# A change to a kernel

A Trainium2 kernel in raw Bass for eight cores. Each change is traced through the code before it is run; then its result is given, and at the end why.

## The inputs

From the reference program:

~~~python
kernel_name = 'mk_sandwich_d1_jaxref_1024_862c37'
def setup_inputs(seed: int = 0):
    np.random.seed(seed)
    _w = jnp.asarray
    def _L0_attn_setup():
        import jax, jax.numpy as jnp
        import numpy as np
        B, T = (4, 4096)
        D_MODEL, N_HEADS = (1024, 16)
        N_SINKS, WINDOW = (4, 512)
        D_HEAD = D_MODEL // N_HEADS
        key = jax.random.key(seed)
        k1, k2, k3, k4, k5 = jax.random.split(key, 5)
        s = D_MODEL ** (-0.5)
        x = jax.random.normal(k1, (B, T, D_MODEL), dtype=jnp.float32)
        Wq = jax.random.normal(k2, (D_MODEL, D_MODEL), dtype=jnp.float32) * s
        Wk = jax.random.normal(k3, (D_MODEL, D_MODEL), dtype=jnp.float32) * s
        Wv = jax.random.normal(k4, (D_MODEL, D_MODEL), dtype=jnp.float32) * s
        Wo = jax.random.normal(k5, (D_MODEL, D_MODEL), dtype=jnp.float32) * s
        return {'x': x, 'Wq': Wq, 'Wk': Wk, 'Wv': Wv, 'Wo': Wo}
    _L0_attn_in = _L0_attn_setup()
    def _L0_ffn_setup():
        import jax, jax.numpy as jnp
        import numpy as np
        def _bitlinear(x, w_latent):
            scale = jax.lax.stop_gradient(jnp.clip(jnp.mean(jnp.abs(w_latent), axis=1, keepdims=True), 1e-05, None))
            tern = jnp.clip(jnp.round(w_latent / scale), -1.0, 1.0)
            w = w_latent + jax.lax.stop_gradient(tern - w_latent)
            return x @ (w * scale).T
        key = jax.random.key(seed)
        ks = jax.random.split(key, 6)
        dim, hidden, rank = (1024, 4096, 16)
        B, S = (4, 4096)
        x = jax.random.normal(ks[0], (B, S, dim), dtype=jnp.float32)
        w_fc = 0.02 * jax.random.normal(ks[1], (hidden, dim), dtype=jnp.float32)
        w_proj = 0.02 * jax.random.normal(ks[2], (dim, hidden), dtype=jnp.float32)
        u = 0.02 * jax.random.normal(ks[3], (hidden, rank), dtype=jnp.float32)
        v = 0.02 * jax.random.normal(ks[4], (rank, dim), dtype=jnp.float32)
        fast_b = jax.random.normal(ks[5], (rank, rank), dtype=jnp.float32)
        gate = jnp.float32(0.05)
        return {'x': x, 'fast_b': fast_b, 'w_fc': w_fc, 'w_proj': w_proj, 'u': u, 'v': v, 'gate': gate}
    _L0_ffn_in = _L0_ffn_setup()
    _d = {
        "L0_attn_x": _L0_attn_in["x"],
        "L0_attn_Wq": _L0_attn_in["Wq"],
        "L0_attn_Wk": _L0_attn_in["Wk"],
        "L0_attn_Wv": _L0_attn_in["Wv"],
        "L0_attn_Wo": _L0_attn_in["Wo"],
        "L0_ffn_fast_b": _L0_ffn_in["fast_b"],
        "L0_ffn_w_fc": _L0_ffn_in["w_fc"],
        "L0_ffn_w_proj": _L0_ffn_in["w_proj"],
        "L0_ffn_u": _L0_ffn_in["u"],
        "L0_ffn_v": _L0_ffn_in["v"],
        "L0_ffn_gate": _L0_ffn_in["gate"],
    }
    _x0 = _d["L0_attn_x"]
    _d["L0_attn_x"] = jax.random.normal(jax.random.fold_in(jax.random.key(seed), 1), (2, 16384, 1024), dtype=_x0.dtype)
    del _x0
    return _d
~~~

## The kernel

This version passes the check below. Parts that the changes do not touch are left out, as marked.

~~~python
import numpy as np
from contextlib import ExitStack
import concourse.bass as bass
import concourse.mybir as mybir
from concourse.bass_utils import run_bass_kernel_spmd
F32 = mybir.dt.float32
BF16 = mybir.dt.bfloat16
FP8 = mybir.dt.float8e4
AF = mybir.ActivationFunctionType
ALU = mybir.AluOpType
AX = mybir.AxisListType
B, T, D = 2, 16384, 1024
# ... lines 13 to 22 left out
TT = 512
NTILE = TOK // TT
NSUB = TT // 128
# ... lines 26 to 28 left out
HCN = HF // 128
# ... lines 30 to 65 left out
def fc_step(j, hc):
    return 15 * (j - 2) + hc // 4
def proj_step(j, k):
    return 15 * (j - 2) + 8 + k
NPROD = 7
SUM_AD, ONLY_A, SUM_AB, DIF_BD, ONLY_D, SUM_CD, DIF_CA = range(NPROD)
# ... lines 72 to 81 left out
STEP_AFTER = {2 * p + 1: p for p in range(NPROD)}
# ... lines 83 to 86 left out
def build_nc():
# ... lines 88 to 109 left out
    with ExitStack() as octx:
# ... lines 111 to 118 left out
        r2 = sbuf("r2", [128, HCN * TT], BF16)
        xnT = sbuf("xnT", [128, DCN * TT], BF16)
        xs = [sbuf(f"xs{i}", [128, D], F32) for i in range(2)]
        xn = [sbuf(f"xn{i}", [128, D], BF16) for i in range(2)]
        rpp = [sbuf(f"rpp{i}", [128, TT], F32) for i in range(2)]
# ... lines 124 to 139 left out
        with ExitStack() as rctx:
            r2b = rctx.enter_context(
                nc.sbuf_tensor("r2b", [128, HCN * TT], BF16))
# ... lines 143 to 190 left out
        fcb = [octx.enter_context(nc.psum_tensor(f"fcb{i}", [128, 512], F32))
               for i in range(3)]
        pjp = octx.enter_context(nc.psum_tensor("pjp", [128, 1024], F32))
        xp = octx.enter_context(nc.psum_tensor("xp", [128, 1024], F32))
        pt = octx.enter_context(nc.psum_tensor("pt", [128, 1024], BF16))
        pjb = [pjp[:, 0:512], pjp[:, 512:1024]]
        xh = [xp[:, 0:512], xp[:, 512:1024]]
        late = [pjb[0], pjb[1], pt[:].bitcast(F32)]
        held = [xh[0], xh[1], fcb[0][:], fcb[1][:]]
# ... lines 200 to 203 left out
        xnT3 = v3(xnT, TT)
# ... lines 205 to 211 left out
               for k in range(2)]
        xr = xy[0:2]
        yy = xy[2:4]
        ctxT3 = ctxT[:, 0:DCN * CN].rearrange("p (c t) -> p c t", t=CN)
        OT3 = OT[:, 0:DCN * NACT].rearrange("p (c t) -> p c t", t=NACT)
        crow = [lrow[:], wsl[1][:].bitcast(F32)]
        yA = ctxT[:, 0:2 * D].bitcast(F32)
        xA = ctxT[:, 2 * D:4 * D].bitcast(F32)
        xB = wsl[0][0:1, :].bitcast(F32)
        spj_pair = s_pj[:].bitcast(BF16).rearrange("p (c o) -> p c o", o=D)
        spj_even = s_pj[:].rearrange("p (c o e) -> p c e o", o=D, e=2)
        quarter = lambda ap: ap.rearrange("p (c o) -> p c o", o=512)
        ring = [quarter(s_pj[:, k * 2 * HF:(k + 1) * 2 * HF])
                for k in range(NRING)]
        xsl = s_pj[:, NRING * 2 * HF:].bitcast(BF16).rearrange(
            "p (c t) -> p c t", t=256)
        stage = [quarter(xnT[:].bitcast(FP8))] + [
            quarter(r2[:, k * HF:(k + 1) * HF].bitcast(FP8))
            for k in range(4)]
        r4 = r2[:].rearrange("p (c e t) -> p c e t", e=2, t=TT)
        qa, qb = r4[:, :, 0, 0:256], r4[:, :, 1, 0:256]
        qc, qd = r4[:, :, 0, 256:512], r4[:, :, 1, 256:512]
        pair = lambda pr: slice(pr * 128, pr * 128 + 128)
        low, high = slice(0, 512), slice(512, 1024)
        t22 = rpp
        sixth = pt[:].bitcast(F32)
# ... lines 238 to 243 stand in the diff
            return xne[i - 6] if i in (6, 7) else xn[i % 2][:]
        def turn_bank(i):
            return (pt[:] if i < NSUB else
                    (pjb[0].bitcast(BF16), pjb[1].bitcast(BF16), pt[:],
                     xb[0])[i - NSUB])
        sem = lambda n: octx.enter_context(nc.semaphore(n))
        d_cst = sem("d_cst")
        d_cv = sem("d_cv")
        d_w = sem("d_w")
        d_us = sem("d_us")
        d_xe = [sem(f"d_xe{i}") for i in range(NSUB)]
        d_idf = sem("d_idf")
        d_x0 = [sem("d_x00"), sem("d_x01")]
        d_stg = [sem(f"d_stg{i}") for i in range(NSLOT)]
        d_tr = [sem(f"d_tr{i}") for i in range(3)]
        d_xs = [sem("d_xs0"), sem("d_xs1")]
        d_xt = [sem("d_xt0"), sem("d_xt1")]
        d_xr = [sem("d_xr0"), sem("d_xr1")]
        d_out = [sem("d_out0"), sem("d_out1")]
        d_row = [sem("d_row0"), sem("d_row1")]
        d_msk = sem("d_msk")
        d_wt = [sem("d_wt0"), sem("d_wt1")]
        d_act = sem("d_act")
        d_pt = sem("d_pt")
        v_pad = sem("v_pad")
        d_xaw = sem("d_xaw")
# ... lines 270 to 285 left out
        a_osc = sem("a_osc")
# ... lines 287 to 313 left out
        v_r2 = sem("v_r2")
# ... lines 315 to 322 left out
        v_y = sem("v_y")
# ... lines 324 to 341 left out
        a_m4 = sem("a_m4")
        v_t11 = sem("v_t11")
        v_t22 = sem("v_t22")
        v_c12 = sem("v_c12")
        v_c22 = sem("v_c22")
        v_c21 = sem("v_c21")
# ... lines 348 to 354 left out
        def _(sync):
# ... lines 356 to 397 left out
            def after_norm2(i):
                sync.wait_ge(v_out, i + 1)
                sync.dma_start(t_out[i * 128:(i + 1) * 128, :], yy[i % 2][:]
                               ).then_inc(d_out[i % 2], 16)
                if i + 2 < NI:
                    load(xr[i % 2], i + 2, d_xr[i % 2])
# ... lines 404 to 416 left out
            def attend(t):
                q, s = divmod(t - T_QUAD, QSTEPS)
                if 0 <= q < 4 and s in STEP_D:
                    h = 4 * q + STEP_D[s]
                    sync.wait_ge(v_pn, h + 1)
                    if h > 0:
                        sync.wait_ge(p_o, h)
                    else:
                        sync.wait_ge(v_pad, 1)
                    sync.dma_start_transpose(
                        PT[:].rearrange("p (c t) -> p c t", t=128), Pb[:]
                    ).then_inc(d_pt, 16)
# ... lines 429 to 461 left out
            for i in range(NSUB):
# ... lines 463 to 465 left out
                after_norm2(i)
# ... lines 467 to 470 left out
            for i in range(NSUB, 2 * NSUB - 1):
                after_norm2(i)
# ... lines 473 to 476 left out
            for j in range(2, NTILE):
                i = NSUB * j
                more = j < NTILE - 1
                sixth_tile = j == NTILE - 2
                attend(fc_step(j, 3))
                if j == 2:
                    after_norm2(i - 1)
                    sync.wait_ge(p_pj, 4 * NSUB)
                    sync.wait_ge(v_bc, 5)
                    sync.wait_ge(a_bc, 2)
                    for p in range(NRING):
                        combined(2, p)
                else:
                    after_norm2(i - 2)
                    after_norm2(i - 1)
                for hc in range(7, HCN, 4):
                    if more and not sixth_tile and hc in (15, 19):
                        k = i + 4 + hc // 4 - 3
                        normed(k)
                        load(xs[k % 2], k + 2, d_xs[k % 2])
                    attend(fc_step(j, hc))
                if more:
                    normed(i + 5)
                    sync.wait_ge(p_fc, HCN * (j + 1))
                    turn(i + 4)
                    turn(i + 5)
                for g in range(1, 2 * NPROD, 2):
                    p = g // 2
                    combined(j, p + NRING)
                    if sixth_tile and g == 1:
                        load(xs[0], NI - 2, d_xs[0])
                        load(xs[1], NI - 1, d_xs[1])
                    if more and g == (7 if sixth_tile else 3):
                        for k in (i + 6, i + 7):
                            normed(k)
# ... lines 512 to 520 stand in the diff
                sync.wait_ge(v_out, NI + half)
                sync.dma_start(t_out[TOK - 128:TOK, cols], yy[1][:, cols]
                               ).then_inc(d_out[1], 16)
            sync.wait_ge(d_out[0], 16 * (NI // 2))
            sync.wait_ge(d_out[1], 16 * (NI // 2) + 16)
        @block.gpsimd
        def _(gp):
            def rows(g):
                if g > 1:
                    gp.wait_ge(v_lnr, g - 1)
                gp.dma_start(crow[g % 2][0:GROWS[g], :],
                             t_ctx[g * 128:g * 128 + GROWS[g], :]
                             ).then_inc(d_row[g % 2], 16)
            def weights(m, src):
                gp.dma_start(wsl[m % 2][:], src).then_inc(d_wt[m % 2], 16)
            piece = lambda t, q: t[q * 128:(q + 1) * 128, :]
            def combined(p):
                k = STAGED[p][0]
                src = (xnT[:] if k == 0 else r2[:, (k - 1) * HF:k * HF])
                gp.dma_start(t_bc[p * 128:(p + 1) * 128, :],
                             src.bitcast(FP8)).then_inc(d_st[k], 16)
            own = [0]
            def settled(inst):
                own[0] += 1
                inst.then_inc(g_own, 1)
                gp.wait_ge(g_own, own[0])
            def group(g):
# ... lines 548 to 591 left out
            combined(ONLY_A)
# ... lines 593 to 605 left out
            combined(DIF_CA)
# ... lines 607 to 631 left out
        def _(te):
# ... lines 633 to 639 left out
                    te.wait_ge(a_ut, 1)
                for dc in range(DCN):
                    tr = te.transpose(turn_bank(i)[:, dc * 128:dc * 128 + 128],
                                      xn_of(i)[:, dc * 128:dc * 128 + 128],
                                      identb[:])
                tr.then_inc(p_xt, 1)
            def unit_in(n):
                if n in BY_PE:
                    te.wait_ge(a_ev, EVAC[n])
                else:
                    te.wait_ge(d_tr[n % 3], TURN_AT[n])
            def rows_in(j):
                if j == 1:
                    te.wait_ge(a_xt, NSUB + 2)
                    te.wait_ge(v_xt, 2)
                    return
                te.wait_ge(d_xt[0], 32 * (j - 1))
                te.wait_ge(d_xt[1], 32 * (j - 1))
            def fc(j, hc):
                n = HCN * j + hc
                if j == 0:
                    if n > 2:
                        te.wait_ge(a_rl, n - 2)
                    unit_in(hc)
                elif j == 1:
                    if hc > 2 and hc % 2 == 1:
# ... lines 666 to 681 stand in the diff
                        s_fc[:, dci * HF + hc * 128:dci * HF + hc * 128 + 128],
                        xnT[:, dci * TT:(dci + 1) * TT],
                        start=(dci == 0), stop=(dci == DCN - 1))
                mm.then_inc(p_fc, 1)
            def proj_part(i, half, lo, hi, dst):
                j, s = divmod(i, NSUB)
                for hc in range(lo, hi):
                    if s == 0 and half == 0 and j == 0:
                        te.wait_ge(a_r2, hc + 1)
                    elif s == 0 and half == 0 and j == 1:
                        te.wait_ge(a_r2, HCN + HCN // 2)
                        te.wait_ge(v_r2, HCN // 2)
                    mm = te.matmul(
                        dst,
                        squares(j)[:, hc * TT + s * 128:
                                   hc * TT + s * 128 + 128],
                        spj_even[:, hc // 2, hc % 2,
                                 half * 512:half * 512 + 512],
                        start=(hc == 0), stop=(hc == HCN - 1))
                return mm
            def proj(i, half):
                n = 2 * i + half
                if i < NSUB:
                    if i > 1:
                        te.wait_ge(v_y, n - 3)
                    else:
                        te.wait_ge(a_rl, 2 * HCN)
                        te.wait_ge(v_r2, HCN // 2)
                    proj_part(i, 1, 0, HCN, pjb[i % 2]).then_inc(p_pj, 2)
                    return
                te.wait_ge(v_y, n - 1)
                proj_part(i, half, 0, HCN, pjb[half]).then_inc(p_pj, 1)
            def prod(j, p, pr):
                m = product(j, p)
                lhs = (xsl, qa, xsl, qb, qd, xsl, qc)[p]
# ... lines 717 to 729 stand in the diff
                    te.wait_ge(v_bd, 2 * (j - 2) + pr + 1)
                    te.wait_ge(a_m1, 2 * (j - 2) + pr + 1)
                elif p == ONLY_D and pr == 0:
                    te.wait_ge(a_m3, 2 * (j - 2) + 2)
                    te.wait_ge(v_t22, 4 * (j - 2) + 2)
                elif p == ONLY_D:
                    te.wait_ge(v_t11, 6 * (j - 2) + 1)
                elif p == SUM_CD:
                    te.wait_ge(v_xcd, 2 * (j - 2) + pr + 1)
                    te.wait_ge(v_t11, 6 * (j - 2) + 2)
                else:
                    te.wait_ge(v_ca, 2 * (j - 2) + pr + 1)
                    te.wait_ge(v_t11, 6 * (j - 2) + pr + 3)
                for c in range(HCN // 2):
                    if p == SUM_AD and pr == 0 and c % 2 == 0:
                        te.wait_ge(v_xs, 8 * (j - 2) + c // 2 + 1)
                    mm = te.matmul(pbank[2 * p + pr], lhs[:, c, pair(pr)],
                                   ring[m % NRING][:, c, :],
                                   start=(c == 0), stop=(c == HCN // 2 - 1))
                mm.then_inc(p_pr, 1)
            def ut(g):
                te.wait_ge(g_us, g + 1)
                te.wait_ge(a_xt, NSUB if g > 0 else 2)
                if g > 0:
                    te.wait_ge(a_ut, g)
                last = [m for m in BY_PE if m <= max(1, GRP * (g - 1))]
                if g > 0 and last:
                    te.wait_ge(a_ev, EVAC[last[-1]])
                for k in range(GRP):
                    c = ((g % 2) * GRP + k) * R
                    tr = te.transpose(pt[0:16, k * 128:k * 128 + 128],
                                      usd[:, c:c + R], identb[:])
                tr.then_inc(p_ut, 1)
            def low_rank(n):
                g, k = divmod(n, GRP)
                c = ((g % 2) * GRP + k) * 128
                te.wait_ge(a_ut, g + 1)
                if n > 1:
                    te.wait_ge(v_lr, n - 1)
                for half in range(2):
                    te.matmul((xh, pjb)[n % 2][half], uTs[0:16, c:c + 128],
# ... lines 771 to 786 left out
            def out_scale(q):
# ... lines 788 to 790 left out
                if q == 4:
                    te.wait_ge(a_osc, 1)
                te.wait_ge(g_thr, NFU // GRP + q + 1)
                te.matmul(fcb[2][:, (q % 4) * 128:(q % 4) * 128 + 128],
# ... lines 795 to 799 left out
            def ln_turn(g):
                n = GROWS[g]
                te.wait_ge(v_lnr, g + 1)
                if g == 0:
                    te.wait_ge(v_y, 1)
                elif g == 1:
                    te.wait_ge(v_y, 3)
# ... lines 807 to 939 left out
            def attend(t):
                if 1 <= t <= NG:
                    ln_turn(t - 1)
                elif T_QUAD <= t < T_LAST:
                    q, s = divmod(t - T_QUAD, QSTEPS)
                    if s < 2:
                        keys(q, s)
                    elif s == 2:
                        queries(q)
                    elif s in (4, 5):
                        values(q, s - 4)
                    elif s in STEP_S:
                        scores(4 * q + STEP_S[s])
                    elif s in STEP_O:
                        weighted(4 * q + STEP_O[s])
                elif t == T_LAST:
                    row_scores()
                elif t == T_LAST + 1:
                    row_turn()
                elif t == T_LAST + 2:
                    row_weighted()
                elif T_WO <= t < T_WO + 4:
                    outputs(t - T_WO)
# ... lines 963 to 965 left out
            for half in range(2):
                mm = te.matmul(pjb[half][0:16, :], fbTg[:],
# ... lines 968 to 1010 left out
            for j in range(NTILE):
                i = NSUB * j
                if j > 1:
                    rows_in(j)
                    for hc in range(HCN):
                        fc(j, hc)
                        if hc % 4 == 3:
                            attend(fc_step(j, hc))
                    for g in range(2 * NPROD):
                        prod(j, *divmod(g, 2))
                        if g in STEP_AFTER:
                            attend(proj_step(j, STEP_AFTER[g]))
# ... lines 1023 to 1027 left out
        def _(sc):
# ... lines 1029 to 1045 left out
            def apply1(i):
                sc.wait_ge(v_x1, i + 1)
                sc.activation(off[0][:, 0:1], mv1[:, 2 * i:2 * i + 1],
                              AF.Copy, scale=-1.0)
                settled(rstd(rs1[:, i:i + 1], lv1[:, i:i + 1],
                             mv1[:, 2 * i + 1:2 * i + 2]))
                settled(sc.activation(off[0][:, 1:2], off[0][:, 0:1],
                                      AF.Copy, scale=rs1[:, i:i + 1]))
                if i < 10:
                    sc.wait_ge(p_xt, i - 3)
                else:
                    sc.wait_ge(d_xt[i % 2], 16 * (i // 2 - 4))
                sc.activation(xn_of(i), xs[i % 2][:], AF.Identity,
                              scale=rs1[:, i:i + 1], bias=off[0][:, 1:2]
                              ).then_inc(a_xn, 1)
# ... lines 1061 to 1064 left out
                settled(rstd(rs2[:, i:i + 1], lv2[:, i:i + 1],
                             mv2[:, 2 * i + 1:2 * i + 2]))
                settled(sc.activation(off[1][:, 1:2], off[1][:, 0:1],
                                      AF.Copy, scale=rs2[:, i:i + 1]))
                sc.activation(yy[i % 2][:], yy[i % 2][:], AF.Identity,
                              scale=rs2[:, i:i + 1], bias=off[1][:, 1:2]
                              ).then_inc(a_n2, 1)
            def turned(i):
                s = i % NSUB
                sc.wait_ge(p_xt, i + 1)
                sc.activation(xnT3[:, :, s * 128:s * 128 + 128],
                              turn_bank(i).rearrange("p (c t) -> p c t",
                                                     t=128),
                              AF.Copy).then_inc(a_xt, 1)
            def relu(j, hc):
                n = HCN * j + hc
                if 1 < n < HCN + 2:
                    sc.wait_ge(a_r2, n - 1)
                elif HCN < n < 2 * HCN + 2 and hc % 2 == 0:
                    sc.wait_ge(a_r2, n - hc // 2 if j == 1 else 3 * HCN // 2)
                elif j == 1 and n > HCN:
                    sc.wait_ge(v_r2, hc // 2)
                elif j > 2 and hc < 2:
                    sc.wait_ge(v_c22, 2 * (j - 3) + hc + 1)
                elif n > 2 * HCN:
                    sc.wait_ge(v_r2, n - 1 - 3 * HCN // 2)
# ... lines 1091 to 1097 stand in the diff
            def square(j, hc):
                if j == 1 and hc == 0:
                    for m in range(NFU - 3, NFU):
                        if m not in BY_PE:
                            sc.wait_ge(d_tr[m % 3], TURN_AT[m])
                if j == 1 and hc in PLACE:
                    sc.wait_ge(v_ab, PLACE[hc] + 1)
                if j == 1 and hc == 28:
                    sc.wait_ge(a_abs, NUNIT)
                if j == 1 and hc == 30:
                    for m in range(NUNIT - 3, NUNIT):
                        if m not in BY_PE:
                            sc.wait_ge(d_tr[m % 3], TURN_AT[m])
                sc.wait_ge(a_rl, HCN * j + hc + 1)
                sc.activation(squares(j)[:, hc * TT:(hc + 1) * TT],
                              rpp[hc % 2][:], AF.Square).then_inc(a_r2, 1)
            def second(hc):
                relu(1, hc)
                if hc % 2 == 0:
                    square(1, hc)
            def combine(p, blk):
                _, (e, h), _ = COMBOS[p]
                k, turns = STAGED[p]
                if turns == 2:
                    sc.wait_ge(d_st[k], 16)
                if k > 0:
# ... lines 1124 to 1131 left out
            def first_part(j, pr):
                i = NSUB * j + pr
                if pr == 0:
                    sc.wait_ge(v_r2, HCN * (j - 2) + HCN // 2 + HCN)
# ... lines 1136 to 1140 left out
            def copy_12(j, pr):
                sc.wait_ge(p_pr, groups_to(j, ONLY_A, pr))
                sc.activation(yy[pr][:, high], pbank[2 * ONLY_A + pr],
                              AF.Copy).then_inc(a_m3, 1)
            def copy_21(j, pr):
# ... lines 1146 to 1148 left out
                sc.activation(c21[pr][:], pbank[2 * ONLY_D + pr],
                              AF.Copy).then_inc(a_m4, 1)
# ... lines 1151 to 1162 left out
            def out_scale(half):
# ... lines 1164 to 1166 left out
                sc.activation(oscb[:, half * 512:half * 512 + 512],
                              fcb[2][:, 0:512], AF.Copy,
                              scale=8.0).then_inc(a_osc, 1)
# ... lines 1170 to 1252 left out
            def attend(t):
                if t < 0:
                    return
                if t <= NG:
                    if t < NG:
                        norm_rstd(t, GROWS[t])
                    if t > 0:
                        ln_turned(t - 1)
                elif t < T_LAST:
                    q, s = divmod(t - T_QUAD, QSTEPS)
                    if s < 2:
                        keys(q, s)
                    elif s == 2:
                        queries(q)
                    elif s in (4, 5):
                        values(q, s - 4)
                    elif s in STEP_S:
                        scores(4 * q + STEP_S[s])
                    elif s in STEP_O:
                        weighted(4 * q + STEP_O[s])
                elif t == T_LAST:
                    row_scores()
                elif t == T_LAST + 1:
                    row_turn()
                elif t == T_LAST + 2:
                    row_weighted()
                elif t < T_WO + 4:
                    outputs(t - T_WO)
                elif t == T_NORM:
                    norm_rstd(NG, 128)
                elif t == T_NORM + 1:
                    norm_rstd(NG + 1, 1)
# ... lines 1285 to 1330 left out
                if n == NFU + 15:
                    out_scale(0)
                if 3 <= n < HCN - 2:
                    relu(0, n - 3)
                    square(0, n - 3)
                if n > 1 and n % GRP == 0 and n + 4 < NFU:
                    ut_copy(n // GRP + 1)
            out_scale(1)
            for hc in LATE:
                second(hc)
            apply1(8)
            norm2(0)
            apply1(9)
            for i in range(1, NSUB):
                norm2(i)
            for blk in range(4):
                combine(SUM_AB, blk)
            for i in range(NSUB, 2 * NSUB - 1):
                norm2(i)
                if i < 6:
                    apply1(6 + i)
                    combine(SUM_CD, 2 * (i - NSUB))
                    combine(SUM_CD, 2 * (i - NSUB) + 1)
            for j in range(2, NTILE):
                i = NSUB * j
                more = j < NTILE - 1
# ... lines 1357 to 1368 stand in the diff
                        first_part(j, g)
                    elif p == ONLY_A:
# ... lines 1371 to 1377 stand in the diff
                        apply1(i + 7)
                    if g in (9, 10):
                        norm2(i + g - 9)
                    if g == 12 and j < NTILE - 1:
                        norm2(i + 2)
            norm2(NI - 2)
            rstd2(NI - 1)
            sc.wait_ge(a_y2, 1)
            sc.wait_ge(v_nm, 1)
            settled(sc.activation(nmean[:, 1:2], nmean[:, 0:1], AF.Copy,
                                  scale=rs2[:, NI - 1:NI]))
            sc.activation(yy[1][:, 512:1024], yy[1][:, 512:1024], AF.Identity,
                          scale=rs2[:, NI - 1:NI],
                          bias=nmean[:, 1:2]).then_inc(a_half, 1)
        @block.vector
        def _(ve):
            own = [0]
            stats_made = [0]
            def settled(inst):
                own[0] += 1
                inst.then_inc(v_own, 1)
                ve.wait_ge(v_own, own[0])
            def rows1(i):
                if i in (2, 3):
                    return x0[i - 2]
                return xe[i - 4] if 4 <= i < 8 else xs[i % 2][:]
            def stats1(i):
                if i in (2, 3):
                    ve.wait_ge(d_x0[i - 2], 16)
                elif 4 <= i < 8:
                    ve.wait_ge(d_xe[i - 4], 16)
                else:
                    ve.wait_ge(d_xs[i % 2], 16 * (1 if i < 2 else i // 2 - 2)
                               + (16 if i == NI - 2 else 0))
                if i > 0:
                    ve.wait_ge(v_x1, i)
                ve.bn_stats(st6[:, 0:6], rows1(i)[:, 0:512])
                settled(ve.bn_stats(st6[:, 6:12], rows1(i)[:, 512:1024]))
                ve.bn_aggr(mv1[:, 2 * i:2 * i + 2], st6[:]).then_inc(v_x1, 1)
            def apply1(i):
                ve.wait_ge(a_x1, i + 1)
                if 1 < i < 6:
                    ve.wait_ge(p_xt, i - 1)
                ve.tensor_scalar(xn_of(i), rows1(i),
                                 mv1[:, 2 * i:2 * i + 1], rs1[:, i:i + 1],
                                 ALU.subtract, ALU.mult).then_inc(v_xn, 1)
            def scaled(i, half):
                n = 2 * i + half
                cols = slice(512 * half, 512 * half + 512)
                if half == 0 and i > 1:
                    ve.wait_ge(d_out[i % 2], 16 * (i // 2))
                if i < NSUB and half == 0:
                    src = held[i]
                    ve.wait_ge(p_early, i + 1)
                else:
                    src = pjb[i % 2] if i < NSUB else pjb[half]
                    ve.wait_ge(p_pj, n + 1)
                ve.tensor_tensor(yy[i % 2][:, cols], src, oscb[:, cols],
                                 ALU.mult).then_inc(v_y, 1)
                ve.wait_ge(v_y, n + 1)
                stat(i, half)
# ... lines 1439 to 1446 left out
            def stats2(i):
                ve.wait_ge(v_st, stats_made[0])
                ve.bn_aggr(mv2[:, 2 * i:2 * i + 2],
                           s2[:, 12 * (i % 2):12 * (i % 2) + 12]
                           ).then_inc(v_y2, 1)
            def plus_x(i):
                ve.wait_ge(a_n2, i + 1)
                ve.wait_ge(d_xr[i % 2], 16 * (i // 2 + 1)
                           + (16 if i == NI - 2 else 0))
                ve.tensor_tensor(yy[i % 2][:], yy[i % 2][:], xr[i % 2][:],
                                 ALU.add).then_inc(v_out, 1)
# ... lines 1458 to 1462 left out
                                                      t=128)
                               ).then_inc(v_xt, 1)
            def last_rows(i):
                ve.wait_ge(v_y2, i + 1)
                ve.tensor_scalar(nmean[:, 0:1], mv2[:, 2 * i:2 * i + 1], -1.0,
                                 None, ALU.mult).then_inc(v_nm, 1)
                ve.wait_ge(d_xr[1], 16 * (i // 2 + 1))
                ve.wait_ge(a_y2, 1)
                settled(ve.tensor_scalar(yy[1][:, 0:512], yy[1][:, 0:512],
                                         mv2[:, 2 * i:2 * i + 1],
                                         rs2[:, i:i + 1],
                                         ALU.subtract, ALU.mult))
                for half in range(2):
                    cols = slice(512 * half, 512 * half + 512)
                    if half == 1:
                        ve.wait_ge(a_half, 1)
                    ve.tensor_tensor(yy[1][:, cols], yy[1][:, cols],
                                     xr[1][:, cols], ALU.add
                                     ).then_inc(v_out, 1)
            def square(j, hc):
                n = HCN * j + hc
                ve.wait_ge(a_rl, n + 1)
                if j == 1 and hc in (1, 29):
                    m = NFU if hc == 1 else NUNIT
                    for k in range(m - 3, m):
                        if k in BY_PE:
# ... lines 1489 to 1495 stand in the diff
                g = n // GRP
                if n % GRP == 0:
                    ve.wait_ge(g_thr, g + 1)
                c = n if n < NFU else NFU + g - NFU // GRP
                if n - 3 in BY_PE:
                    ve.wait_ge(p_un, EVAC[n - 3])
                elif n > 2:
                    ve.wait_ge(d_tr[n % 3], TURN_AT[n - 3])
                if n > 1:
                    ve.wait_ge(v_ab, n - 1)
                if n < NFU:
                    ve.wait_ge(p_lr, 2 * n + 2)
                    ve.scalar_tensor_tensor(
                        below[n % 2][:], stg[SLOT[n]][:], nthr[:, c:c + 1],
                        (xp, pjp)[n % 2][:], ALU.is_lt,
                        ALU.subtract).then_inc(v_lr, 1)
                    ve.wait_ge(v_lr, n + 1)
                else:
                    settled(ve.tensor_scalar(below[n % 2][:],
                                             stg[SLOT[n]][:],
                                             nthr[:, c:c + 1], None,
                                             ALU.is_lt))
                dst, sat = ((tern[n % 3][:], None) if n < NFU else
                            (tern8[n % 3][:], False))
                ve.scalar_tensor_tensor(dst, stg[SLOT[n]][:],
                                        thr[:, c:c + 1], below[n % 2][:],
                                        ALU.is_gt, ALU.subtract,
                                        saturate=sat).then_inc(v_ab, 1)
            def combine(p, blk):
# ... lines 1525 to 1538 left out
                if blk == (2 if p == DIF_CA else 3):
                    made.then_inc(v_bc, 1)
            def sum_ad(j, blk):
                if j == 2 and blk == 0:
                    ve.wait_ge(a_bc, 2)
                    ve.wait_ge(p_pj, 4 * NSUB)
                c = slice(2 * blk, 2 * blk + 2)
                ve.wait_ge(v_r2, HCN * (j - 2) + HCN // 2 + 4 * blk + 4)
                ve.tensor_tensor(xsl[:, c, :], qa[:, c, :], qd[:, c, :],
                                 ALU.add).then_inc(v_xs, 1)
# ... lines 1549 to 1572 left out
            def add_11(j, pr, p):
# ... lines 1574 to 1576 left out
                else:
                    ve.wait_ge(v_t11, 6 * (j - 2) + 2 * k + pr - 1)
                if p == ONLY_D:
                    ve.wait_ge(a_m4, 2 * (j - 2) + pr + 1)
                ve.wait_ge(p_pr, groups_to(j, p, pr))
                ve.tensor_tensor(yy[pr][:, low], yy[pr][:, low],
                                 pbank[2 * p + pr],
                                 ALU.subtract if k == 0 else ALU.add
                                 ).then_inc(v_t11, 1)
            def add_22(j, pr, p):
                k = (ONLY_A, SUM_CD).index(p)
# ... lines 1588 to 1595 left out
            def add_21(j, pr):
                ve.wait_ge(a_m4, 2 * (j - 2) + pr + 1)
                ve.tensor_tensor(c21[pr][:], c21[pr][:],
                                 pbank[2 * SUM_CD + pr], ALU.add
                                 ).then_inc(v_c21, 1)
# ... lines 1601 to 1605 left out
            def y11(j, pr):
                ve.wait_ge(v_t11, 6 * (j - 2) + pr + 5)
# ... lines 1608 to 1610 left out
            def y22(j, pr):
# ... lines 1612 to 1614 left out
                ve.wait_ge(p_pr, groups_to(j, DIF_CA, pr))
                ve.tensor_tensor(yy[pr][:, high], t22[pr][:],
                                 pbank[2 * DIF_CA + pr], ALU.add
                                 ).then_inc(v_c22, 1)
                ve.wait_ge(v_c22, 2 * (j - 2) + pr + 1)
# ... lines 1620 to 1622 left out
            def y21(j, pr):
                i = NSUB * j + 2 + pr
                ve.wait_ge(d_out[i % 2], 16 * (i // 2))
                ve.wait_ge(v_c21, 2 * (j - 2) + pr + 1)
# ... lines 1627 to 1696 left out
            def attend_end(t):
                q, s = divmod(t - T_QUAD, QSTEPS)
                if 0 <= t < NG:
                    ln_end(t)
                elif 0 <= q < 4 and s in STEP_S:
                    weights_of(4 * q + STEP_S[s])
                elif t == T_NORM:
                    residual_end(0, yA, xA)
                elif t == T_NORM + 1:
                    residual_end(1, yB[:], xB)
            def attend(t):
                if 0 <= t < NG:
                    ln(t)
                elif T_QUAD <= t < T_LAST:
                    q, s = divmod(t - T_QUAD, QSTEPS)
                    if s in STEP_S:
                        scores(4 * q + STEP_S[s])
                elif t == T_LAST:
                    row_scores()
                elif t == T_NORM:
                    residual(0, yA)
                elif t == T_NORM + 1:
                    residual(1, yB[:])
            stats1(0)
            stats1(1)
            apply1(0)
            apply1(1)
            stats1(2)
            apply1(2)
            stats1(3)
            cut(0)
            apply1(3)
            cut(1)
            for n in range(NUNIT):
# ... lines 1731 to 1738 left out
                if n + 1 in STATS:
                    stats1(STATS[n + 1])
                if n in STATS:
                    apply1(STATS[n])
# ... lines 1743 to 1745 left out
            ve.wait_ge(a_osc, 2)
            made = [(p, b) for p in (SUM_AD, ONLY_A, DIF_BD, ONLY_D)
                    for b in range(4)] + [(DIF_CA, 3)]
            for i in range(2 * NSUB - 1):
                scaled(i, 0)
                if i < 2:
                    stats1(8 + i)
                elif i in (4, 5):
                    stats1(6 + i)
                if i > 3:
                    for p, b in made[:2]:
                        combine(p, b)
                    made = made[2:]
                scaled(i, 1)
                stats2(i)
                for p, b in made[:1 if i < NSUB else 2]:
                    combine(p, b)
                made = made[1 if i < NSUB else 2:]
                plus_x(i)
            scaled(2 * NSUB - 1, 0)
            for p, b in made:
                combine(p, b)
            for j in range(2, NTILE):
                i = NSUB * j
                more = j < NTILE - 1
                sixth_tile = j == NTILE - 2
                if j > 2:
                    y22(j - 1, 1)
                    attend(proj_step(j - 1, 6))
                    y21(j - 1, 1)
                for hc in range(HCN):
                    if j == 2 and hc % 8 == 0:
# ... lines 1778 to 1803 stand in the diff
                    p, pr = divmod(g, 2)
                    if p == SUM_AD:
                        sum_ab(j, pr)
                    elif p == ONLY_A:
                        add_22(j, pr, p)
                        if pr == 1:
                            dif_bd(j, 0)
                            dif_bd(j, 1)
                    elif p == SUM_AB:
                        add_12(j, pr)
                        add_11(j, pr, p)
                        sum_cd(j, pr)
                    elif p == DIF_BD:
                        add_11(j, pr, p)
                        y12(j, pr)
                        dif_ca(j, pr)
                    elif p == ONLY_D:
                        add_11(j, pr, p)
# ... lines 1822 to 1830 stand in the diff
                        stats2(i + 2)
                    if g % 2 == 0 and g > 0:
                        attend_end(proj_step(j, p - 1))
                    if sixth_tile and g in (4, 5):
                        stats1(i + 2 + g)
                    if g in STEP_AFTER:
                        attend(proj_step(j, STEP_AFTER[g]))
            y22(NTILE - 1, 1)
            y21(NTILE - 1, 1)
            stats2(NI - 1)
            plus_x(NI - 2)
            last_rows(NI - 1)
    return nc
def _stage_inputs(L0_attn_x, Wq, Wk, Wv, Wo, fast_b, w_fc, w_proj, u, v, gate):
    x = np.ascontiguousarray(np.asarray(L0_attn_x, dtype=np.float32))
    def _stw(W):
        W = np.asarray(W, np.float32)
        return np.ascontiguousarray(
            W.reshape(DCN, 128, 4, 256).transpose(2, 1, 0, 3).reshape(
                512, DCN * 256))
    shared = {
        "wq": _stw(Wq),
        "wk": _stw(Wk),
        "wv": _stw(Wv),
        "wo": _stw(Wo),
        "wfc": np.ascontiguousarray(np.asarray(w_fc, np.float32)),
# ... lines 1857 to 1906 left out
~~~

## The check

Each version is built for the chip and then run in the instruction-level simulator with its race detector on. The run must end, and the outputs must be finite and agree with the reference within bounds. A version can fail by a data race, a semaphore race, a deadlock, NaN or inf, wrong values, a read of memory that it has not written, or a refusal by the build. The simulator fills memory that was never written with NaN and refuses most reads of bytes that still belong to an earlier tile. The race detector takes semaphore waits and drains, with what follows from them, as order. Queue order serves between TensorE's matmuls and transposes, except in the row-tile case below; on another engine it does not order a compute instruction's write after an earlier compute instruction's read, whatever the distance. It also counts as data races, when nothing orders them, two engines on one PSUM bank and 32-partition quadrant, reads included; two matmuls from different row tiles of one tiling mode into one bank and quadrant; and two Pool instructions in which different Q7 cores both read or both write the same 16 partitions, the cores being counted from each operand's start partition. A wait on an engine's compute instruction covers its earlier compute instructions. Most reads of SBUF or PSUM bytes last written under another tensor's name are refused, padding included.

## Change 1, to the kernel above

~~~diff
--- before.py
+++ after.py
@@ -238,6 +238,13 @@
         pbank = [pjb[0], pjb[1], sixth, fcb[0][:], fcb[1][:], fcb[2][:],
                  pjb[0], pjb[1], fcb[0][:], fcb[1][:], fcb[2][:], sixth,
                  pjb[0], pjb[1]]
+        six = [fcb[0][:], fcb[1][:], fcb[2][:], sixth, pjb[0], pjb[1]]
+        def chunk_bank(j, hc):
+            if j > 1:
+                return six[hc % 6]
+            return late[hc % 3] if j == 1 else fcb[hc % 3][:, 0:TT]
+        def squared(j, hc):
+            return HCN * (j - 2) + HCN // 2 + hc + 1
         def squares(j):
             return r2b if j == 1 else r2
         def xn_of(i):
@@ -512,9 +519,9 @@
                             turn(k)
                             if not sixth_tile:
                                 load(xs[k % 2], k + 2, d_xs[k % 2])
-                    if p in (4, 5):
-                        after_norm2(i + p - 4)
                     attend(proj_step(j, p))
+                    if p in (5, 6):
+                        after_norm2(i + p - 5)
             after_norm2(NI - 2)
             for half in range(2):
                 cols = slice(512 * half, 512 * half + 512)
@@ -666,16 +673,20 @@
                         te.wait_ge(a_rl, n - 2)
                     elif hc > 2:
                         te.wait_ge(v_r2, hc // 2 - 1)
-                elif n - 3 >= 2 * HCN:
-                    te.wait_ge(v_r2, n - 2 - 3 * HCN // 2)
-                if j == 2 and hc < 3:
-                    te.wait_ge((v_y, a_osc, v_y)[hc], (7, 2, 5)[hc])
-                elif j > 2 and hc < 3 and n % 3 < 2:
-                    te.wait_ge(a_m4, 2 * (j - 3) + n % 3 + 1)
-                    te.wait_ge(v_t11, 6 * (j - 3) + n % 3 + 5)
-                elif j > 2 and hc < 3:
-                    te.wait_ge(v_c21, 2 * (j - 3) + 1)
-                bank = late[hc % 3] if j == 1 else fcb[n % 3][:, 0:TT]
+                elif hc > 5:
+                    te.wait_ge(v_r2, squared(j, hc - 6))
+                elif j == 2 and hc < 3:
+                    te.wait_ge((v_y, v_y, a_osc)[hc], (5, 7, 2)[hc])
+                elif j == 2 and hc > 3:
+                    te.wait_ge(v_y, 4 * NSUB + hc - 5)
+                elif j > 2 and hc < 2:
+                    te.wait_ge(a_m4, 2 * (j - 3) + hc + 1)
+                    te.wait_ge(v_t11, 6 * (j - 3) + hc + 5)
+                elif j > 2 and hc < 4:
+                    te.wait_ge(v_c21, 2 * (j - 3) + hc - 1)
+                elif j > 2:
+                    te.wait_ge(v_c22, 2 * (j - 3) + hc - 3)
+                bank = chunk_bank(j, hc)
                 for dci in range(DCN):
                     mm = te.matmul(
                         bank,
@@ -717,13 +728,7 @@
                 if pr == 0:
                     te.wait_ge(d_ring[m % NRING], 16 * (m // NRING + 1))
                 if p == SUM_AD:
-                    if j == 2:
-                        te.wait_ge(v_y, 4 * NSUB)
-                    else:
-                        te.wait_ge(v_c22, 2 * (j - 3) + pr + 1)
-                elif p == ONLY_A:
-                    if pr == 0 and j > 2:
-                        te.wait_ge(v_c21, 2 * (j - 3) + 2)
+                    te.wait_ge(v_r2, squared(j, 28 + pr))
                 elif p == SUM_AB:
                     te.wait_ge(v_xab, 2 * (j - 2) + pr + 1)
                 elif p == DIF_BD:
@@ -1091,7 +1096,7 @@
                 if j == 0 and hc % GRP == 0:
                     sc.wait_ge(g_thr, hc // GRP + 1)
                 sc.wait_ge(p_fc, n + 1)
-                bank = late[hc % 3] if j == 1 else fcb[n % 3][:, 0:TT]
+                bank = chunk_bank(j, hc)
                 scale = thr if j == 0 or (j == 1 and hc % 2 == 0) else hsc2
                 sc.activation(rpp[n % 2][:], bank, AF.Relu,
                               scale=scale[:, hc:hc + 1]).then_inc(a_rl, 1)
@@ -1357,12 +1362,15 @@
                 sixth_tile = j == NTILE - 2
                 for hc in range(HCN):
                     relu(j, hc)
+                    if hc == 0 and j > 2:
+                        attend(proj_step(j - 1, 6))
+                    elif hc % 4 == 0 and hc > 0:
+                        attend(fc_step(j, hc - 1))
                     if hc == 3:
                         norm2(i - 1)
-                    if hc % 4 == 3:
-                        attend(fc_step(j, hc))
-                    if more and hc in (10, 13):
-                        apply1(i + 4 + (hc - 10) // 3)
+                    if more and hc in (11, 15):
+                        apply1(i + 4 + (hc - 11) // 4)
+                attend(fc_step(j, HCN - 1))
                 for g in range(2 * NPROD):
                     p = g // 2
                     if g < 2:
@@ -1371,7 +1379,7 @@
                         copy_12(j, g % 2)
                     elif p == ONLY_D:
                         copy_21(j, g % 2)
-                    if g in STEP_AFTER:
+                    if g in STEP_AFTER and g < 13:
                         attend(proj_step(j, STEP_AFTER[g]))
                     if more and g == (5 if sixth_tile else 1):
                         apply1(i + 6)
@@ -1489,7 +1497,7 @@
                             ve.wait_ge(p_un, EVAC[k])
                         else:
                             ve.wait_ge(d_tr[k % 3], TURN_AT[k])
-                bank = late[hc % 3] if j == 1 else fcb[n % 3][:, 0:TT]
+                bank = chunk_bank(j, hc)
                 ve.tensor_tensor(squares(j)[:, hc * TT:(hc + 1) * TT], bank,
                                  rpp[n % 2][:], ALU.mult).then_inc(v_r2, 1)
             def cut(n):
@@ -1778,26 +1786,29 @@
                         k = 1 + hc // 8
                         ve.wait_ge(d_st[k], 32 if k < 3 else 16)
                     square(j, hc)
-                    if hc % 4 == 0 and hc > 0:
-                        attend_end(fc_step(j, hc - 1))
-                    if hc == 0 and j > 2:
-                        attend_end(proj_step(j - 1, 6))
+                    if hc == 0 and j == 2:
+                        scaled(i - 1, 1)
+                    if hc == 0:
                         stats2(i - 1)
-                    elif hc == 0:
-                        scaled(i - 1, 1)
-                        stats2(i - 1)
-                    elif hc == 1 and j > 2:
-                        plus_x(i - 2)
-                    elif hc == 5:
-                        plus_x(i - 1)
-                    elif more and hc in (9, 11):
-                        stats1(i + 4 + (hc - 9) // 2)
-                    elif more and not sixth_tile and hc in (22, 25):
-                        stats1(i + 6 + (hc - 22) // 3)
                     if j == 2 and hc in (1, 2, 3):
                         combine(DIF_CA, hc - 1)
+                    if hc == 1 and j > 2:
+                        attend_end(proj_step(j - 1, 6))
+                    elif hc % 4 == 1 and hc > 1:
+                        attend_end(fc_step(j, hc - 2))
+                    elif hc == 2 and j > 2:
+                        plus_x(i - 2)
+                    elif hc == 6:
+                        plus_x(i - 1)
+                    elif more and hc in (10, 14):
+                        stats1(i + 4 + (hc - 10) // 4)
+                    elif more and not sixth_tile and hc in (22, 26):
+                        stats1(i + 6 + (hc - 22) // 4)
+                    if hc % 4 == 0 and hc > 0:
+                        sum_ad(j, hc // 4 - 1)
+                    if hc == HCN - 1:
+                        sum_ad(j, hc // 4)
                     if hc % 4 == 3:
-                        sum_ad(j, hc // 4)
                         attend(fc_step(j, hc))
                 attend_end(fc_step(j, HCN - 1))
                 for g in range(2 * NPROD - 1):
@@ -1822,9 +1833,9 @@
                         y11(j, pr)
                         stats2(i + pr)
                     elif p == SUM_CD:
+                        plus_x(i + pr)
                         add_22(j, pr, p)
                         add_21(j, pr)
-                        plus_x(i + pr)
                     elif pr == 0:
                         y22(j, 0)
                         y21(j, 0)
~~~

### Trace

1. The hunks, in order.
 - Shared setup: adds `six` (fcb0, fcb1, fcb2, `sixth`, pjb0, pjb1), `chunk_bank` and `squared`.
 - Sync: `after_norm2(i)` and `after_norm2(i+1)` move from p = 4, 5 (before `attend`) to p = 5, 6 (after it).
 - TensorE `fc`: new waits on v_r2, v_y, a_osc, a_m4, v_t11, v_c21, v_c22, and a bank taken from six.
 - TensorE `prod`: SUM_AD waits on v_r2, and the `elif p == ONLY_A` arm goes.
 - ScalarE `relu`: takes `chunk_bank`.
 - ScalarE loop: `attend` comes one relu later, `apply1` at hc 11 and 15, and `attend` at g = 13 goes.
 - VectorE `square`: takes `chunk_bank`.
 - VectorE loop: `stats2`, `plus_x`, `stats1`, `sum_ad`, `attend_end` shift. In SUM_CD `plus_x` now precedes `add_22` and `add_21`.

2. Setup. TOK = 2·16384/8 = 4096, so NTILE = 8 with TT = 512. The fc list has HCN = 32 chunks. `sixth` is the fp32 view of `pt`, already a product bank, and each entry of six is 512 fp32, one bank. For j = 2, `squared(2, 0)` = 0 + 16 + 0 + 1 = 17. The j = 1 tile left v_r2 at 16, so the count is right. `squared(2, 31)` = 48, and j = 3 begins at 49.

3. Does fc reuse a bank too early within a tile? hc = 6 writes fcb0 and waits `squared(j, 0)`, the last reader of chunk 0. hc = 31 writes fcb1 and waits `squared(j, 25)`, and 25 % 6 = 1. The square itself waits a_rl, so the ScalarE read is done too. Closed.

4. Does the first tile, j = 2, enter on free banks?
 - hc 0: fcb0 was `held[2]`, read by `scaled(2,0)`, which makes v_y 5; matches.
 - hc 1: fcb1, `scaled(3,0)`, v_y 7; matches.
 - hc 2: fcb2, a_osc 2.
 - hc 3: `sixth` has no new wait, but `proj_part` for j = 1 has already made TensorE wait for a_r2 48 and v_r2 16, which end all j = 1 reads of `late[2]`.
 - hc 4, 5: v_y 15 and 16, from `scaled(7,0)` and `scaled(7,1)`. The second runs on VectorE after `square(2,0)`, which needs only chunk 0. Closed, without a cycle.

5. Later tiles, j = 3.
 - hc 0, 1: the last users are ONLY_D in fcb0 and fcb1, read by `copy_21` (a_m4 1, 2) and `add_11` (v_t11 5, 6).
 - hc 2, 3: SUM_CD in fcb2 and sixth; v_c21 1, 2 come from `add_21`, which follows `add_22`.
 - hc 4, 5: DIF_CA in pjb0 and pjb1, v_c22 1, 2; VectorE does `y22(j-1,1)` before its first square.
 All six match.

6. `prod`, taken by p. SUM_AD writes pjb[pr]; the last fc users are hc 28 and 29, and `squared(j, 28 + pr)` covers them. What does ONLY_A do now that its arm is removed? The arms that remain are `if p == SUM_AD`, `elif p == SUM_AB`, `elif p == DIF_BD`, `elif p == ONLY_D and pr == 0`, `elif p == ONLY_D`, `elif p == SUM_CD`, and a bare `else:`. The old arm did nothing for most calls, yet it also kept ONLY_A (p = 1) out of that `else:`. ONLY_A now matches no named arm and enters it:
 `te.wait_ge(v_ca, 2 * (j - 2) + pr + 1)`
 `te.wait_ge(v_t11, 6 * (j - 2) + pr + 3)`.
 For j = 2, g = 2 this is v_ca ≥ 1 and v_t11 ≥ 3.

7. Who could supply those counts? `dif_ca(j, pr)` is called only by VectorE in its `elif p == DIF_BD` arm, after `add_11(j, pr, p)` and `y12`. v_t11 is raised by `add_11`: SUM_AB gives 1 and 2, DIF_BD gives 3 and 4, ONLY_D gives 5 and 6, in line with the fc waits of step 5. `add_11` first has `ve.wait_ge(p_pr, groups_to(j, p, pr))`, so v_t11 = 3 needs product group DIF_BD pr 0, which is g = 6 on TensorE. TensorE stands at g = 2, and its stream is in program order, so g = 6 is never issued. The body of `dif_ca` is left out, but the v_t11 wait decides the point with printed lines alone.

8. Could an earlier tile have left the semaphores high enough? j = 2 is the first tile that calls `prod`, and the counts start at 0. A body that resets or pre-raises v_t11 would contradict the v_t11 constants of fc and ONLY_D. So nothing supplies the value.
 VectorE then stops at g = 2 in `add_22(j, 0, ONLY_A)`, whose result needs the ONLY_A group. ScalarE at g = 3 stops in `copy_12` on p_pr, having no pr 1 group. Sync stops behind them on rows or products that never come.

9. The other hunks, briefly.
 - The ScalarE `attend` after `relu(j, 4k)` needs VectorE's `attend` at hc 4k−1, and VectorE's `attend_end` comes at 4k+1: no cycle.
 - `apply1` at hc 11 and 15 follows `stats1` at 10 and 14.
 - `sum_ad` blk b runs at hc 4b+4 and blk 7 at 31, each after its v_r2 wait; SUM_AD's v_xs waits reach 8 before ONLY_A.
 - `plus_x(i)` at g = 10 needs `norm2(i)`, issued by ScalarE at g = 9.
 - In Sync, `y21(j, 0)` needs row i's store, which now follows `attend(proj_step(j, 5))`. If STEP_D used the same step as STEP_S this would close a second cycle; those tables are left out.

10. Weighing. The bank and count changes in fc and SUM_AD hold, and no unordered access shows before the stop. The fall-through of ONLY_A into DIF_CA's waits is met in the first product tile, j = 2, on every schedule: TensorE waits for a result derived from a product it issues four groups later. The forecast is a run that stops with TensorE, VectorE and ScalarE waiting on each other.

Verdict before the run: it deadlocks (chance of passing: 2 in 100).

### Result

The version deadlocked.

~~~text
DeadlockException: Deadlock detected!
simulate(): machine quiescent with 5 timeline(s) still parked — deadlock:
  Core 0: PE waits for DVE, DVE waits for ACT, ACT waits for PE.
  Core 0: PE is stuck at I-2815 (EventSemaphore, just before kernel.py:751): v_ca (Sem214) is 0 and must be >= 1. DVE I-9311 (TensorTensor, kernel.py:1573) would add 1, but comes 39 instructions after I-9272, where DVE is stuck; 11 more instructions would add to it.
  Core 0: DVE is stuck at I-9272 (EventSemaphore, just before kernel.py:1601): a_m3 (Sem217) is 0 and must be >= 1. ACT I-7351 (Activation, kernel.py:1148) would add 1, but comes 1 instruction after I-7350, where ACT is stuck; 11 more instructions would add to it.
  Core 0: ACT is stuck at I-7350 (EventSemaphore, just before kernel.py:1148): p_pr (Sem215) is 2 and must be >= 3. PE I-2832 (Matmult, kernel.py:751) would add 1, but comes 17 instructions after I-2815, where PE is stuck; 81 more instructions would add to it.
  Core 0: PL is stuck at I-742 (EventSemaphore, just before kernel.py:542): p_q (Sem165) is 0 and must be >= 1. PE I-2868 (Matmult, kernel.py:850) would add 1, but comes 53 instructions after I-2815, where PE is stuck; 3 more instructions would add to it.
  Core 0: SP is stuck at I-305 (EventSemaphore, just before kernel.py:420): p_pr (Sem215) is 2 and must be >= 4. PE I-2832 (Matmult, kernel.py:751) would add 1, but comes 17 instructions after I-2815, where PE is stuck; 81 more instructions would add to it.
~~~

## Trying a fix

Steps 6 and 7 found this fault: PE's missing `v_ca` >= 1 is the first wait of the bare `else:`, entered by ONLY_A at j = 2, pr = 0. A repair must limit that arm to DIF_CA; restoring the old ONLY_A arm would add a now redundant wait.

~~~diff
--- before.py
+++ after.py
@@ -743,5 +743,5 @@
                     te.wait_ge(v_xcd, 2 * (j - 2) + pr + 1)
                     te.wait_ge(v_t11, 6 * (j - 2) + 2)
-                else:
+                elif p == DIF_CA:
                     te.wait_ge(v_ca, 2 * (j - 2) + pr + 1)
                     te.wait_ge(v_t11, 6 * (j - 2) + pr + 3)
~~~

ONLY_A then issues without a wait of its own. Its banks are `sixth` and fcb0, last used by chunks 27 and 30. SUM_AD has already waited for `v_xs` to reach 8 in the tile, which follows all 32 squares, so both banks are free. The remaining risk is a second fault that the stop hid: the shifted `attend` calls and Sync's later stores depend on left-out bodies and step tables. The printed order shows no cycle there. Chance of passing: 84 in 100.

The patched version passed the check.

The run confirms that ending the `else:` was enough and that the check finds no second fault behind it; the patched version was not run on a chip. The patch cures the fault. It adds no order, gives up no part of the change, and lets ONLY_A start on banks that earlier waits have freed. An arm `elif p == ONLY_A: pass` would do the same. The run tested the moved `attend` calls and stores only together, so none is proven alone.

## Why change 1 failed

A wait whose only source depends on the waiter's own later work never ends; the rule follows from each engine's program order. Before the change, the ONLY_A arm did two jobs: it held its wait, and it kept that product out of DIF_CA's arm. A chip would hang too (not run); the Trainium skill's page on debugging hangs lists unsatisfiable semaphore waits as a cause.

The trace in hindsight. The forecast of a deadlock was right. Steps 6 and 7 decided it.

Step 8 is false in "ScalarE at g = 3 stops in `copy_12` on p_pr, having no pr 1 group". p_pr is 2 and must reach 3, and a_m3 is still 0, so ScalarE is at g = 2, the pr 0 copy.

Step 7 rested on v_t11 because the `dif_ca` body is left out. The possible second cycle of step 9, through `STEP_D` and the later row store, is settled: the patched version keeps that order and does not deadlock.

To carry over. When an arm of an if/elif chain ending in a bare `else:` is deleted, list which cases now reach the `else:`, and check whether its waits can be met before the waiting engine's own later work.
